# A change to a kernel

A Trainium2 kernel in raw Bass. Each change is traced through the code before it is run; then its result is given, and at the end why.

## The inputs

From the reference program:

~~~python
kernel_name = 'mk_recurrent_d1_jaxref_r8_f4af7a'
~~~

The reference program's inputs, by name, type and shape:

~~~text
L0_attn_x: float32 [4, 256, 512]
L0_attn_wq: float32 [512, 4096]
L0_attn_wk: float32 [512, 1024]
L0_attn_wv: float32 [512, 1024]
L0_attn_wo: float32 [4096, 512]
L0_ffn_w1: int32 [5504, 64]
L0_ffn_s1: float32 [11008]
L0_ffn_w2: int32 [5504, 64]
L0_ffn_s2: float32 [11008]
L0_ffn_w3: int32 [5504, 64]
L0_ffn_s3: float32 [11008]
~~~

## The kernel

This version passes the check below. Parts that the changes do not touch are left out, as marked.

~~~python
from contextlib import ExitStack
import numpy as np
import concourse.bass as bass
from concourse import mybir
B, SEQ, D = 4, 256, 512
HD, NQ, NKV = 128, 32, 8
GH = NQ // NKV
HALF = HD // 2
F = 1376
GROUP = 64
P = 128
TOK = B * SEQ
NT = TOK // P
DT = D // P
IT = 512
FT = -(-F // P)
FR = F - (FT - 1) * P
PK = DT * P
FP = FT * P
EPS = 1e-5
SM = float(HD) ** -0.5
NEG = -3.0e38
TOP = 3.0e38
RING = 5
CHUNKS = 6 + GH
ALL_W = CHUNKS * NKV
ALL_Y = NT * NKV
C_COS, C_SIN, C_MASK, C_ID, C_W = 0, SEQ, 2 * SEQ, 2 * SEQ + 4 * P, 2 * SEQ + 5 * P
def build(nc, x, wq, wk, wv, wo, w13, s13, w2, s2, const, shifts, side, out):
    f32, f32r, i32 = mybir.dt.float32, mybir.dt.float32r, mybir.dt.int32
    ALU, ACT = mybir.AluOpType, mybir.ActivationFunctionType
# ... lines 32 to 37 left out
    with ctx:
        def sb(name, shape, dt, at=ctx):
            return at.enter_context(nc.sbuf_tensor(name, shape, dt))
        def sem(name):
            return ctx.enter_context(nc.semaphore(name))
# ... lines 43 to 47 left out
        raw = sb("raw", [P, RING, D], f32)
        xh = sb("xh", [P, DT, TOK], f32r)
        xl = sb("xl", [P, DT, TOK], f32r)
        main = ctx.enter_context(ExitStack())
        ffn = ctx.enter_context(ExitStack())
        W13h = sb("W13h", [P, 2, 2, DT, P], f32r, ffn)
        W13l = sb("W13l", [P, 2, 2, DT, P], f32r, ffn)
        pk = sb("pk", [P, 2, 2, PK], i32, ffn)
        sc = sb("sc", [P, 2, 2, PK], f32, ffn)
        nib = sb("nib", [P, 2, PK], i32, ffn)
        W13 = sb("W13", [P, 2, PK], f32, ffn)
        act_h = sb("act_h", [P, 2, IT], f32, ffn)
        pk2 = sb("pk2", [P, 2, D], i32, ffn)
        sc2 = sb("sc2", [P, 2, D], f32, ffn)
        nib2 = sb("nib2", [P, D], i32, ffn)
        W2 = sb("W2", [P, 2, D], f32, ffn)
        shc = sb("shc", [P, 6], i32, ffn)
        warm = sb("warm", [P, 4], f32, ffn)
        sfirst = sb("sfirst", [2, 2, 2, PK], f32, ffn)
        sides = sb("sides", [2, P], f32, ffn)
        stat = sb("stat", [P, NT, 6], f32, ffn)
        mv = sb("mv", [P, NT, 2], f32, ffn)
        std = sb("std", [P, 4, NT], f32, ffn)
        early = ffn.enter_context(ExitStack())
        xn = sb("xn", [P, NT, D], f32, early)
        early.close()
        hh = sb("hh", [P, 4, TOK], f32r, ffn)
        hl = sb("hl", [P, 4, TOK], f32r, ffn)
        W2h = sb("W2h", [P, FT, D], f32r, ffn)
        W2l = sb("W2l", [P, FT, D], f32r, ffn)
        ffn.close()
        wih = sb("wih", [P, 6, DT, P], f32r, main)
        wil = sb("wil", [P, 6, DT, P], f32r, main)
        swap = sb("swap", [P, 2, IT], f32, main)
        vT = sb("vT", [P, IT], f32, main)
# ... lines 83 to 103 left out
        bank = [ctx.enter_context(nc.psum_tensor(f"bank{i}", [P, 512], f32)) for i in range(8)]
        S_B, PJ_B, T_B, O_B = bank[0:2], bank[2:4], bank[4:6], bank[6:8]
        X_B = (0, 1, 6, 7, 0, 1, 6, 7)
        F_B = (7, 6, 1, 0)
        const_in, id_in, shift_in, out_done = sem("const_in"), sem("id_in"), sem("shift_in"), sem("out_done")
        x_in = [sem(f"x_in{i}") for i in range(NT)]
        w13_in = [[sem(f"w13_in{i}{m}") for m in range(2)] for i in range(2)]
        w2_in = [sem(f"w2_in{i}") for i in range(2)]
        raw_in = [sem(f"raw_in{i}") for i in range(RING)]
# ... lines 113 to 117 left out
        nib2_done, W2_done, W2h_done, W2l_done = (
            sem("nib2_done"), sem("W2_done"), sem("W2h_done"), sem("W2l_done"))
        warm_set, sfirst_in, sfirst_ps = sem("warm_set"), sem("sfirst_in"), sem("sfirst_ps")
        ab_ps, silu_done, h_done, hh_done, hl_done = (
            sem("ab_ps"), sem("silu_done"), sem("h_done"), sem("hh_done"), sem("hl_done"))
# ... lines 123 to 136 left out
        def wait(eng, s, value):
            if isinstance(value, int) and value <= 0:
                return
            eng.wait_ge(s, value)
        def cnt(per, g, bp, c):
            return 2 * per * g + (per * bp + c)
        PARTS = ((0, 1), (2, 3), (4, 5, 6, 7))
        def part_of(i):
            return [i in tiles for tiles in PARTS].index(True)
        def turn(t, half):
            return 2 * half + t if t < 2 else 2 * t + half
        def second(ap):
            return ap.rearrange("p (b t n) -> p b t n", b=2, t=2)[:, :, 1, :]
        def spread(ap, *sizes):
            return ap.to_broadcast(list(sizes))
        block = ctx.enter_context(nc.Block())
        def wo_chunk(g, h):
            return CHUNKS * g + (6 + h)
        def in_chunk(g, c):
            return CHUNKS * g + c
        @block.sync
        def _(sp):
            def load_x(i):
                sp.dma_start(xn[:, i, :], x_v[:, i, :]).then_inc(x_in[i], 16)
            def load13(t, m):
                wait(sp, W13_done, 2 * t + m - 3)
                s = t % 2
                for half in range(2):
                    rows = slice(half * HALF, half * HALF + HALF)
                    sp.dma_start(pk[rows, s, m, :], w13[:, t, m, :]).then_inc(w13_in[s][m], 16)
                    if t > 1:
                        sp.dma_start(sc[rows, s, m, :], s13[half, t, m:m + 1, :].to_broadcast([HALF, PK])) \
                            .then_inc(w13_in[s][m], 16)
            def load2(t):
                wait(sp, W2_done, t - 1)
                sp.dma_start(pk2[:, t % 2, :], w2[t]).then_inc(w2_in[t % 2], 16)
                sp.dma_start(sc2[:, t % 2, :], s2[t]).then_inc(w2_in[t % 2], 16)
            load_x(0)
            load_x(1)
            load13(0, 0)
            load13(0, 1)
            load_x(2)
            load_x(3)
            load13(1, 0)
            for i in range(4, NT):
                load_x(i)
            load13(1, 1)
            for t in range(2, FT):
                for m in range(2):
                    load13(t, m)
                if t == 2:
                    sp.dma_start(cst[:, 0:C_ID], const[:, 0:C_ID]).then_inc(const_in, 16)
                load2(t - 2)
            load2(FT - 2)
            load2(FT - 1)
            def load_in(w, g, c):
                src = (wk_v, wv_v)[c][:, :, bass.ds(g * HD, HD)] if c < 2 else \
                    wq_v[:, :, bass.ds(g * (GH * HD) + (c - 2) * HD, HD)]
                s = w if isinstance(w, int) else c + CHUNKS
                sp.dma_start(raw[:, s % RING, :].rearrange("p (t n) -> p t n", t=DT), src) \
                    .then_inc(raw_in[s % RING], 16)
            for c in range(6):
                wait(sp, wl_done, c - RING + 1)
                load_in(c, 0, c)
            def group_loads(g, last):
                for h in range(GH):
                    wait(sp, wl_done, wo_chunk(g, h) - RING + 1)
                    sp.dma_start(raw[:, (6 + h) % RING, :], wo[bass.ds(g * (GH * HD) + h * HD, HD), :]) \
                        .then_inc(raw_in[(6 + h) % RING], 16)
                if not last:
                    for c in range(6):
                        wait(sp, wl_done, in_chunk(g + 1, c) - RING + 1)
                        load_in(None, g + 1, c)
            group_loads(0, False)
            with sp.Fori(1, NKV - 1) as g:
                group_loads(g, False)
            group_loads(NKV - 1, True)
            for t in range(NT):
                if t < RING:
                    sp.wait_ge(wl_done, ALL_W + t - RING + 1)
                else:
                    sp.wait_ge(rest_done, t - RING + 1)
                sp.dma_start(raw[:, (ALL_W + t) % RING, :], x_v[:, t, :]).then_inc(raw_in[(ALL_W + t) % RING], 16)
            for t in range(NT - 1):
                if t < NT - 2:
                    sp.wait_ge(final, t + 1)
                else:
                    sp.wait_ge(last_final, 1)
                sp.dma_start(out_v[:, t, :], gate[:, t, :]).then_inc(out_done, 16)
# ... lines 226 to 231 left out
        def _(pool):
            def w13_first(t, m):
                pool.wait_ge(W13h_done, 2 * t + m + 1)
                nc.gpsimd.tensor_tensor(W13l[:, t, m].rearrange("p t n -> p (t n)"), W13[:, m, :],
                                        W13h[:, t, m].rearrange("p t n -> p (t n)").bitcast(f32),
                                        ALU.subtract).then_inc(W13l_first, 1)
            def hid_lo(t, half):
                n = turn(t, half)
                pool.wait_ge(hh_done, n + 1)
                cols = slice(half * IT, half * IT + IT)
                nc.gpsimd.tensor_tensor(hl[:, t % 4, cols], act_h[:, n % 2, :], hh[:, t % 4, cols].bitcast(f32),
                                        ALU.subtract).then_inc(hl_done, 1)
            def w2_lo(t):
                pool.wait_ge(W2h_done, t + 1)
                nc.gpsimd.tensor_tensor(W2l[:, t, :], W2[:, t % 2, :], W2h[:, t, :].bitcast(f32),
                                        ALU.subtract).then_inc(W2l_done, 1)
# ... lines 248 to 261 left out
            def w_lo(w, slot, hi, lo):
                pool.wait_ge(wh_done, w + 1)
                nc.gpsimd.tensor_tensor(lo, raw[:, slot, :], hi.bitcast(f32), ALU.subtract).then_inc(wl_done, 1)
            def flat(ap):
                return ap.rearrange("p t n -> p (t n)")
            def lo_in(g, c):
                w_lo(in_chunk(g, c), c % RING, flat(wih[:, c]), flat(wil[:, c]))
            def lo_wo(g, h):
                w_lo(wo_chunk(g, h), (6 + h) % RING, woh[:, h, :], wol[:, h, :])
            def sin_part(g, bp, c):
                s = (5 * bp + c) % 2
                pool.wait_ge(swapped, cnt(5, g, bp, c + 1))
                v = swap[:, s, :].rearrange("p (b n) -> p b n", b=2)
                nc.gpsimd.tensor_tensor(v, v, spread(sin.unsqueeze(1), P, 2, SEQ), ALU.mult).then_inc(sin_done, 1)
                pool.wait_ge(sin_done, cnt(5, g, bp, c + 1))
                pool.wait_ge(cos_done, cnt(5, g, bp, c + 1))
                dst = q[:, c - 1, :] if c else k[:, bp, :]
                nc.gpsimd.tensor_tensor(dst, dst, swap[:, s, :], ALU.add).then_inc(rope_done, 1)
# ... lines 280 to 285 left out
            def near(g, bp, b):
                m = spread(keep.unsqueeze(1), P, GH, P)
                for p_, s_, out_ in ((ph, ph_done, ph), (pl, pl_done, pl)):
                    pool.wait_ge(s_, cnt(4, g, bp, 2 * b + 2))
                    wait(pool, o_ps, cnt(4, g, bp, 2 * b))
                    nc.gpsimd.tensor_tensor(out_[:, 2, :].rearrange("p (h n) -> p h n", h=GH),
                                            p_[:, 1, :].bitcast(f32).rearrange("p (h n) -> p h n", h=GH), m,
                                            ALU.mult).then_inc(kept, 1)
            def rest_product(t):
                pool.wait_ge(acc_done, 8 * (NKV - 2) + t + 1)
                pool.wait_ge(gate_done, NT)
                nc.gpsimd.tensor_tensor(acc[:, t, :], acc[:, t, :], gate[:, t, :], ALU.mult).then_inc(rest_mul, 1)
            def rest_sum(t):
                w = ALL_W + t
                pool.wait_ge(rest_mul, t + 1)
                pool.wait_ge(raw_in[w % RING], 16 * (w // RING + 1))
                nc.gpsimd.tensor_tensor(acc[:, t, :], acc[:, t, :], raw[:, w % RING, :], ALU.add) \
                    .then_inc(rest_done, 1)
            def add_rest(t):
                pool.wait_ge(acc_done, 8 * (NKV - 1) + t + 1)
                nc.gpsimd.tensor_tensor(gate[:, t, :], gate[:, t, :], acc[:, t, :], ALU.add).then_inc(final, 1)
# ... lines 307 to 347 left out
            def group(g, last=False):
                step(g, 0, last)
                step(g, 1, last)
# ... lines 351 to 368 left out
            group(NKV - 2)
            group(NKV - 1, True)
        @block.scalar
        def _(act):
            def root(part):
                act.wait_ge(ln_small, 6 * part + 1)
                cols = slice(PARTS[part][0], PARTS[part][-1] + 1)
                nc.scalar.activation(std[:, 1, cols], std[:, 0, cols], ACT.Sqrt).then_inc(std_done, 1)
            def norm(i):
                act.wait_ge(ln_small, 6 * part_of(i) + 6)
                nc.scalar.activation(xn[:, i, :], xn[:, i, :], ACT.Identity, bias=std[:, 0, i:i + 1],
                                     scale=std[:, 3, i:i + 1]).then_inc(xn_done, 1)
            def x_hi(i):
                act.wait_ge(xT_ps, i + 1)
                nc.scalar.activation(xh[:, :, i * P:(i + 1) * P],
                                     bank[X_B[i]][:, :].rearrange("p (t n) -> p t n", t=DT),
                                     ACT.Copy).then_inc(xh_done, 1)
            def w13_hi(t, m):
                act.wait_ge(W13_done, 2 * t + m + 1)
                if t > 1:
                    act.wait_ge(ab_ps, 2 * turn(t - 2, 1) + 2)
                nc.scalar.activation(W13h[:, t % 2, m].rearrange("p t n -> p (t n)"), W13[:, m, :],
                                     ACT.Copy).then_inc(W13h_done, 1)
            def silu(t, half):
                n = turn(t, half)
                act.wait_ge(ab_ps, 2 * n + 1)
                wait(act, hl_done, n - 1)
                nc.scalar.activation(act_h[:, n % 2, :], bank[2 + 2 * (n % 2)][:, :], ACT.Silu).then_inc(silu_done, 1)
            def hid_hi(t, half):
                n = turn(t, half)
                act.wait_ge(h_done, n + 1)
                wait(act, ffn_ps, NT * (t // 2 - 1))
                nc.scalar.activation(hh[:, t % 4, half * IT:half * IT + IT], act_h[:, n % 2, :],
                                     ACT.Copy).then_inc(hh_done, 1)
            def w2_hi(t):
                act.wait_ge(W2_done, t + 1)
                nc.scalar.activation(W2h[:, t, :], W2[:, t % 2, :], ACT.Copy).then_inc(W2h_done, 1)
            act.dma_start(sfirst[:, :, :, :], s13[:, 0:2, :, :]).then_inc(sfirst_in, 16)
            act.dma_start(sides[:, :], side).then_inc(sfirst_in, 16)
            act.dma_start(shc[:, :], shifts).then_inc(shift_in, 16)
            act.dma_start(ident, const[:, C_ID:C_ID + P]).then_inc(id_in, 16)
            act.wait_ge(warm_set, 1)
            nc.scalar.activation(warm[:, 1:2], warm[:, 0:1], ACT.Sqrt)
            root(0)
            norm(1)
            x_hi(0)
            w13_hi(0, 0)
            x_hi(1)
            w13_hi(0, 1)
            root(1)
            norm(3)
            x_hi(2)
            x_hi(3)
            w13_hi(1, 0)
            root(2)
            nc.scalar.activation(warm[:, 2:3], warm[:, 0:1], ACT.Silu)
            norm(5)
            norm(7)
            w13_hi(1, 1)
            x_hi(4)
            x_hi(5)
            silu(0, 0)
            x_hi(6)
            x_hi(7)
            hid_hi(0, 0)
            silu(1, 0)
            hid_hi(1, 0)
            silu(0, 1)
            hid_hi(0, 1)
            w13_hi(2, 0)
            w13_hi(2, 1)
            silu(1, 1)
            hid_hi(1, 1)
            w13_hi(3, 0)
            w13_hi(3, 1)
            w2_hi(0)
            for t in range(2, FT):
                silu(t, 0)
                hid_hi(t, 0)
                w2_hi(t - 1 if t < FT - 1 else t)
                if t == FT - 2:
                    w2_hi(t)
                silu(t, 1)
                hid_hi(t, 1)
                if t + 2 < FT:
                    w13_hi(t + 2, 0)
                    w13_hi(t + 2, 1)
            def w_hi(slot, use, hi):
                act.wait_ge(raw_in[slot], 16 * use)
                nc.scalar.activation(hi, raw[:, slot, :], ACT.Copy).then_inc(wh_done, 1)
            def hi_in(g, c):
                wait(act, proj_ps, cnt(6, g, -1, c + 1))
                w_hi(c % RING, 2 * g + (c // RING + 1), wih[:, c].rearrange("p t n -> p (t n)"))
            def hi_wo(g, h):
                wait(act, y_ps, 8 * g)
                w_hi((6 + h) % RING, 2 * g + ((6 + h) // RING + 1), woh[:, h, :])
            def halves(g, bp, c):
                a = 5 * bp + c
                act.wait_ge(proj_ps, cnt(6, g, bp, (c + 2 if c else 1)))
                wait(act, rope_done, cnt(5, g, bp, c - 1))
                src = PJ_B[(c + 1 if c else 0) % 2]
                nc.scalar.activation(swap[0:HALF, a % 2, :], src[HALF:P, :], ACT.Copy)
                nc.scalar.activation(swap[HALF:P, a % 2, :], src[0:HALF, :], ACT.Copy).then_inc(swapped, 1)
            def kq_hi(g, bp, c):
                act.wait_ge(rope_done, cnt(5, g, bp, c + 1))
                if c:
                    nc.scalar.activation(qh[:, c - 1], second(q[:, c - 1]), ACT.Copy).then_inc(khq_done, 1)
                else:
                    wait(act, scores_ps, cnt(8, g, bp, -8))
                    nc.scalar.activation(kh[:, bp, :], k[:, bp, :], ACT.Copy).then_inc(khq_done, 1)
            def v_out(g, bp):
                act.wait_ge(proj_ps, cnt(6, g, bp, 2))
                wait(act, v_ps, cnt(1, g, bp, 0))
                nc.scalar.activation(vT[:, :], PJ_B[1][:, :], ACT.Copy).then_inc(vT_done, 1)
            def v_hi(g, bp, t_bank):
                act.wait_ge(v_ps, cnt(1, g, bp, 1))
                wait(act, o_ps, cnt(4, g, bp, -4))
                wait(act, vdl_done, cnt(1, g, bp, 0))
                tiles = t_bank[:, :].rearrange("p (t n) -> p t n", n=HD)
                nc.scalar.activation(vd[:, :, :], tiles[:, 1::2, :], ACT.Copy)
                nc.scalar.activation(vh[:, bp, 0::2, :], tiles[:, 0::2, :], ACT.Copy).then_inc(vh_done, 1)
            def vd_hi(g, bp):
                act.wait_ge(vd_done, cnt(1, g, bp, 1))
                nc.scalar.activation(vh[:, bp, 1::2, :], vd[:, :, :], ACT.Copy).then_inc(vdh_done, 1)
            def exps(g, bp, b, h):
                s = 4 * b + h
                act.wait_ge(masked, cnt(8, g, bp, s + 1))
                for i, (c0, c1) in enumerate(((0, P), (P, 2 * P))):
                    e = nc.scalar.activation(probs[:, s, c0:c1], probs[:, s, c0:c1], ACT.Exp,
                                             bias=nmx[:, s, i:i + 1], scale=-1.0, accum_out=rsum[:, s, i:i + 1])
                e.then_inc(exp_done, 1)
            def weigh(g, bp, b, h):
                s = 4 * b + h
                act.wait_ge(rinv_done, cnt(8, g, bp, s + 1))
                for i, (c0, c1) in enumerate(((0, P), (P, 2 * P))):
                    m = nc.scalar.activation(probs[:, s, c0:c1], probs[:, s, c0:c1], ACT.Copy,
                                             scale=rinv[:, s, i:i + 1])
                m.then_inc(probs_done, 1)
            def p_hi(g, bp, b, r):
                j = 3 * b + r
                act.wait_ge(pT_ps, cnt(4, g, bp, 2 * b + r + 1))
                wait(act, o_ps, cnt(4, g, bp, 2 * b))
                nc.scalar.activation(ph[:, r, :], T_B[(5 * bp + j) % 2][:, :], ACT.Copy).then_inc(ph_done, 1)
            def o_hi(g, bp, j):
                act.wait_ge(o_ps, cnt(4, g, bp, j + 1))
                wait(act, y_ps, cnt(4, g, bp, j - 3))
                nc.scalar.activation(oh[:, j].rearrange("p h n -> p (h n)"), O_B[j % 2][:, :],
                                     ACT.Copy).then_inc(oh_done, 1)
# ... lines 517 to 519 left out
            def gates(tiles):
                for t in tiles:
                    act.wait_ge(ffn_read, 5 * NT + t + 1)
                    nc.scalar.activation(gate[:, t, :], gate[:, t, :], ACT.Silu).then_inc(gate_done, 1)
# ... lines 524 to 644 left out
            def group(g, last=False):
                step(g, 0, last)
                step(g, 1, last)
            first_step()
            step(0, 1, False)
            with act.Fori(1, NKV - 1) as g:
                group(g)
            group(NKV - 1, True)
        @block.vector
        def _(dve):
            def stats(i):
                dve.wait_ge(x_in[i], 16)
                nc.vector.bn_stats(stat[:, i, :], xn[:, i, :]).then_inc(stats_done, 1)
            def scales(part, between):
                tiles = PARTS[part]
                first, last = tiles[0], tiles[-1] + 1
                for i in tiles:
                    dve.wait_ge(stats_done, i + 1)
                    nc.vector.bn_aggr(mv[:, i, :], stat[:, i, :]).then_inc(mv_done, 1)
                dve.wait_ge(mv_done, last)
                v, r0, r, t = [std[:, n, first:last] for n in (0, 1, 2, 3)]
                nc.vector.tensor_scalar(v, mv[:, first:last, 1], EPS, None, ALU.add).then_inc(ln_small, 1)
                between()
                dve.wait_ge(std_done, part + 1)
                nc.vector.reciprocal(r, r0).then_inc(ln_small, 1)
                dve.wait_ge(ln_small, 6 * part + 2)
                nc.vector.tensor_tensor(t, r, r, ALU.mult).then_inc(ln_small, 1)
                dve.wait_ge(ln_small, 6 * part + 3)
                nc.vector.scalar_tensor_tensor(out=r0, in0=t, scalar=-0.5, in1=v, op0=ALU.mult,
                                               op1=ALU.mult).then_inc(ln_small, 1)
                dve.wait_ge(ln_small, 6 * part + 4)
                nc.vector.scalar_tensor_tensor(out=t, in0=r0, scalar=1.5, in1=r, op0=ALU.add,
                                               op1=ALU.mult).then_inc(ln_small, 1)
                dve.wait_ge(ln_small, 6 * part + 5)
                nc.vector.scalar_tensor_tensor(out=v, in0=mv[:, first:last, 0], scalar=-1.0, in1=t, op0=ALU.mult,
                                               op1=ALU.mult).then_inc(ln_small, 1)
            def norm_here(i):
                dve.wait_ge(ln_small, 6 * part_of(i) + 5)
                nc.vector.tensor_scalar(xn[:, i, :], xn[:, i, :], mv[:, i, 0:1], std[:, 3, i:i + 1],
                                        ALU.subtract, ALU.mult).then_inc(xn_here, 1)
            def x_lo(i):
                dve.wait_ge(xh_done, i + 1)
                cols = slice(i * P, (i + 1) * P)
                nc.vector.tensor_tensor(xl[:, :, cols], bank[X_B[i]][:, :].rearrange("p (t n) -> p t n", t=DT),
                                        xh[:, :, cols].bitcast(f32), ALU.subtract).then_inc(xl_done, 1)
            def nib13(t, m):
                s = t % 2
                dve.wait_ge(w13_in[s][m], 64 * (t // 2) + 32)
                wait(dve, W13_done, 2 * t + m)
                nc.vector.tensor_scalar(nib[:, m, :], pk[:, s, m, :], shc[:, 4:5], shc[:, 5:6],
                                        ALU.logical_shift_left, ALU.arith_shift_right).then_inc(nib_done, 1)
            def scale13(t, m):
                s = t % 2
                if t < 2:
                    dve.wait_ge(sfirst_ps, 2 * t + m + 1)
                if 1 <= t <= 2:
                    dve.wait_ge(W13l_first, 2 * t + m - 1)
                dve.wait_ge(nib_done, 2 * t + m + 1)
                scale = bank[2 + 2 * t + m][:, :] if t < 2 else sc[:, s, m, :]
                nc.vector.tensor_tensor(W13[:, m, :], nib[:, m, :], scale, ALU.mult).then_inc(W13_done, 1)
            def dequant13(t, m):
                nib13(t, m)
                scale13(t, m)
            def w13_lo(t, m):
                dve.wait_ge(W13h_done, 2 * t + m + 1)
                nc.vector.tensor_tensor(W13l[:, t % 2, m].rearrange("p t n -> p (t n)"), W13[:, m, :],
                                        W13h[:, t % 2, m].rearrange("p t n -> p (t n)").bitcast(f32),
                                        ALU.subtract).then_inc(W13l_done, 1)
            def hid(t, half):
                n = turn(t, half)
                dve.wait_ge(silu_done, n + 1)
                dve.wait_ge(ab_ps, 2 * n + 2)
                nc.vector.tensor_tensor(act_h[:, n % 2, :], act_h[:, n % 2, :], bank[3 + 2 * (n % 2)][:, :],
                                        ALU.mult).then_inc(h_done, 1)
            def dequant2(t):
# ... lines 720 to 726 left out
                dve.wait_ge(nib2_done, 2 * t + 1)
                nc.vector.tensor_scalar(nib2[:, :], nib2[:, :], 28, None, ALU.arith_shift_right) \
                    .then_inc(nib2_done, 1)
                dve.wait_ge(nib2_done, 2 * t + 2)
                wait(dve, W2l_done, t - 1)
                nc.vector.tensor_tensor(W2[:, s, :], nib2[:, :], sc2[:, s, :], ALU.mult).then_inc(W2_done, 1)
            def ffn_add(u, tiles=range(NT)):
                for i in tiles:
                    dve.wait_ge(ffn_ps, 8 * u + (i + 1))
                    src = bank[F_B[i % 4]][:, :]
                    if u == 0:
                        nc.vector.tensor_copy(gate[:, i, :], src).then_inc(ffn_read, 1)
                    else:
                        dve.wait_ge(ffn_read, 8 * u + (i - 7))
                        nc.vector.tensor_tensor(gate[:, i, :], gate[:, i, :], src, ALU.add).then_inc(ffn_read, 1)
            nc.vector.memset(warm[:, :], 1.0).then_inc(warm_set, 1)
            stats(0)
            stats(1)
            dve.wait_ge(shift_in, 16)
            scales(0, lambda: nib13(0, 0))
            norm_here(0)
            scale13(0, 0)
            stats(2)
            x_lo(0)
            stats(3)
            x_lo(1)
            dequant13(0, 1)
            scales(1, lambda: nib13(1, 0))
            norm_here(2)
            scale13(1, 0)
            stats(4)
            x_lo(2)
            x_lo(3)
            stats(5)
            stats(6)
            stats(7)
            scales(2, lambda: nib13(1, 1))
            norm_here(4)
            norm_here(6)
            scale13(1, 1)
            x_lo(4)
            x_lo(5)
            hid(0, 0)
            x_lo(6)
            x_lo(7)
            dequant13(2, 0)
            hid(1, 0)
            dequant13(2, 1)
            hid(0, 1)
            w13_lo(2, 0)
            w13_lo(2, 1)
            dequant13(3, 0)
            dequant13(3, 1)
            hid(1, 1)
            w13_lo(3, 0)
            w13_lo(3, 1)
            dequant2(0)
            for t in range(2, FT):
                if t + 2 < FT:
                    dequant13(t + 2, 0)
                hid(t, 0)
                if t + 2 < FT:
                    dequant13(t + 2, 1)
                dequant2(t - 1 if t < FT - 1 else t)
                if t == FT - 2:
                    dequant2(t)
# ... lines 793 to 804 left out
            def cos_part(g, bp, c):
                dve.wait_ge(swapped, cnt(5, g, bp, c + 1))
                if c == 0:
                    wait(dve, scores_ps, cnt(8, g, bp, -8))
                dst = q[:, c - 1, :] if c else k[:, bp, :]
                nc.vector.tensor_tensor(dst.rearrange("p (b n) -> p b n", b=2),
                                        PJ_B[(c + 1 if c else 0) % 2][:, :].rearrange("p (b n) -> p b n", b=2),
                                        spread(cos.unsqueeze(1), P, 2, SEQ), ALU.mult).then_inc(cos_done, 1)
            def kq_lo(g, bp, c):
                dve.wait_ge(khq_done, cnt(5, g, bp, c + 1))
                if c:
                    nc.vector.tensor_tensor(ql[:, c - 1], second(q[:, c - 1]), qh[:, c - 1].bitcast(f32),
                                            ALU.subtract).then_inc(klq_done, 1)
                else:
                    nc.vector.tensor_tensor(kl[:, bp, :], k[:, bp, :], kh[:, bp, :].bitcast(f32),
                                            ALU.subtract).then_inc(klq_done, 1)
            def masking(g, bp, b, h0, heads=2):
                wait(dve, pT_ps, cnt(4, g, bp, 2 * b - 2))
                for h in range(h0, h0 + heads):
# ... lines 824 to 830 left out
                    for i, (src, add) in enumerate(((own, causal), (both, plain))):
                        m = nc.vector.tensor_tensor_reduce(
                            out=probs[:, s, i * P:(i + 1) * P], in0=src, in1=add, scale=-SM, scalar=TOP,
                            op0=ALU.add, op1=ALU.min, accum_out=nmx[:, s, i:i + 1])
                    m.then_inc(masked, 1)
            def inverse(g, bp, b, h):
                s = 4 * b + h
                dve.wait_ge(exp_done, cnt(8, g, bp, s + 1))
                nc.vector.reciprocal(rinv[:, s, :], rsum[:, s, :]).then_inc(rinv_done, 1)
            def both(g, bp, b, h0):
                s = 4 * b + h0
                dve.wait_ge(exp_done, cnt(8, g, bp, s + 2))
                nc.vector.reciprocal(rinv[:, s:s + 2, :], rsum[:, s:s + 2, :]).then_inc(rinv_done, 2)
                dve.wait_ge(rinv_done, cnt(8, g, bp, s + 2))
                v = probs[:, s:s + 2, :].rearrange("p h (t n) -> p (h t) n", t=2)
                w = rinv[:, s:s + 2, :].rearrange("p h t -> p (h t)").unsqueeze(2)
                nc.vector.tensor_tensor(v, v, spread(w, P, 4, P), ALU.mult).then_inc(probs_done, 2)
            def p_lo(g, bp, b, r):
                dve.wait_ge(ph_done, cnt(4, g, bp, 2 * b + r + 1))
                nc.vector.tensor_tensor(pl[:, r, :], T_B[(5 * bp + 3 * b + r) % 2][:, :], ph[:, r, :].bitcast(f32),
                                        ALU.subtract).then_inc(pl_done, 1)
            def v_lo(g, bp, t_bank):
                tiles = t_bank[:, :].rearrange("p (t n) -> p t n", n=HD)
                dve.wait_ge(vh_done, cnt(1, g, bp, 1))
                nc.vector.tensor_tensor(vd[:, :, :], vd[:, :, :], tiles[:, 0::2, :], ALU.subtract).then_inc(vd_done, 1)
                nc.vector.tensor_tensor(vl[:, bp, 0::2, :], tiles[:, 0::2, :], vh[:, bp, 0::2, :].bitcast(f32),
                                        ALU.subtract).then_inc(vl_done, 1)
            def vd_lo(g, bp):
                dve.wait_ge(vdh_done, cnt(1, g, bp, 1))
                nc.vector.tensor_tensor(vl[:, bp, 1::2, :], vd[:, :, :], vh[:, bp, 1::2, :].bitcast(f32),
                                        ALU.subtract).then_inc(vdl_done, 1)
            def o_lo(g, bp, j):
                dve.wait_ge(oh_done, cnt(4, g, bp, j + 1))
                nc.vector.tensor_tensor(ol[:, j].rearrange("p h n -> p (h n)"), O_B[j % 2][:, :],
                                        oh[:, j].rearrange("p h n -> p (h n)").bitcast(f32),
                                        ALU.subtract).then_inc(ol_done, 1)
            def accumulate(g, bp, t):
                dve.wait_ge(y_ps, cnt(4, g, bp, t + 1))
                wait(dve, acc_done, cnt(4, g, bp, t - 7))
                a, o = acc[:, 4 * bp + t, :], O_B[t % 2][:, :]
                if isinstance(g, int) and g == 0:
                    nc.vector.tensor_copy(a, o).then_inc(acc_done, 1)
                else:
                    nc.vector.tensor_tensor(a, a, o, ALU.add).then_inc(acc_done, 1)
            def finish(bp, t):
                n = 4 * bp + t
                dve.wait_ge(y_ps, cnt(4, NKV - 1, bp, t + 1))
                dve.wait_ge(rest_done, n + 1)
                nc.vector.tensor_tensor(gate[:, n, :], O_B[t % 2][:, :], gate[:, n, :], ALU.mult).then_inc(acc_done, 1)
                if n == NT - 2:
                    dve.wait_ge(acc_done, 8 * (NKV - 1) + n + 1)
                    nc.vector.tensor_tensor(gate[:, n, :], gate[:, n, :], acc[:, n, :], ALU.add) \
                        .then_inc(last_final, 1)
            def finish_last():
                n = NT - 1
                dve.wait_ge(y_ps, cnt(4, NKV - 1, 1, 4))
                dve.wait_ge(rest_done, NT)
                for half in range(2):
                    cols = slice(half * D // 2, (half + 1) * D // 2)
                    nc.vector.tensor_tensor(gate[:, n, cols], O_B[1][:, cols], gate[:, n, cols], ALU.mult) \
                        .then_inc(acc_done, 1)
                    dve.wait_ge(acc_done, ALL_Y + half)
                    nc.vector.tensor_tensor(gate[:, n, cols], gate[:, n, cols], acc[:, n, cols], ALU.add) \
                        .then_inc(last_final, 1)
# ... lines 895 to 1018 left out
            def group(g, last=False):
                step(g, 0, last)
                step(g, 1, last)
            first_step()
            step(0, 1, False)
            with dve.Fori(1, NKV - 1) as g:
                group(g)
            group(NKV - 1, True)
        @block.tensor
        def _(pe):
            def three(out_, pairs, ahead=None):
                n = len(pairs)
                for i, (sh, sl, mh, ml) in enumerate(pairs):
                    if ahead and i in ahead:
                        ahead[i]()
                    nc.tensor.matmul(out_, sh, mh, start=(i == 0), stop=False)
                    nc.tensor.matmul(out_, sh, ml, start=False, stop=False)
                    m = nc.tensor.matmul(out_, sl, mh, start=False, stop=(i == n - 1))
                return m
            def x_turn(i):
                pe.wait_ge(xn_done if i % 2 else xn_here, i // 2 + 1)
                wait(pe, xl_done, i - 3)
                for d in range(DT):
                    m = nc.tensor.transpose(bank[X_B[i]][:, d * P:(d + 1) * P], xn[:, i, d * P:(d + 1) * P], ident)
                m.then_inc(xT_ps, 1)
            def w13_mult(t, half, m, ahead=None):
                n, s = turn(t, half), t % 2
                wait(pe, h_done, n - 1)
                if t < 2:
                    pe.wait_ge(xl_done, 4 * half + 4)
                    pe.wait_ge(W13l_first, 2 * t + m + 1)
                else:
                    pe.wait_ge(W13l_done, 2 * t + m - 3)
                cols = slice(half * IT, half * IT + IT)
                three(bank[2 + 2 * (n % 2) + m][:, :],
                      [(W13h[:, s, m, d, :], W13l[:, s, m, d, :], xh[:, d, cols], xl[:, d, cols])
                       for d in range(DT)], ahead).then_inc(ab_ps, 1)
            def w13_start(m, part, ahead=None):
                cols = slice(2 * part * P, (2 * part + 2) * P)
                pe.wait_ge(W13l_first, m + 1)
                pe.wait_ge(xl_done, 2 * part + 2)
                i = three(bank[2 + m][:, cols],
                          [(W13h[:, 0, m, d, :], W13l[:, 0, m, d, :], xh[:, d, cols], xl[:, d, cols])
                           for d in range(DT)], ahead)
                if part:
                    i.then_inc(ab_ps, 1)
            def w13_tile(t):
                for half in range(2):
                    for m in range(2):
                        w13_mult(t, half, m)
            def w2_mult(u, pair, tiles=range(NT)):
                pe.wait_ge(W2l_done, 2 * u + len(pair))
                pe.wait_ge(hl_done, 4 * u + 2 * len(pair))
                for i in tiles:
                    wait(pe, ffn_read, 8 * u + (i - 3))
                    cols = slice(i * P, (i + 1) * P)
                    three(bank[F_B[i % 4]][:, :],
                          [(hh[:, (2 * u + e) % 4, cols], hl[:, (2 * u + e) % 4, cols], W2h[:, 2 * u + e, :],
                            W2l[:, 2 * u + e, :]) for e in pair]).then_inc(ffn_ps, 1)
            def scale_rows(t, m):
                nc.tensor.matmul(bank[2 + 2 * t + m][:, :], sides[:, :], sfirst[:, t, m, :], start=True,
                                 stop=True).then_inc(sfirst_ps, 1)
            pe.wait_ge(sfirst_in, 32)
            scale_rows(0, 0)
            scale_rows(0, 1)
            pe.wait_ge(id_in, 16)
            x_turn(0)
            x_turn(1)
            scale_rows(1, 0)
            w13_start(0, 0)
            scale_rows(1, 1)
            w13_start(1, 0, {2: lambda: x_turn(2), 3: lambda: x_turn(3)})
            w13_start(0, 1)
            w13_start(1, 1)
            w13_mult(1, 0, 0, {2: lambda: x_turn(4), 3: lambda: x_turn(5)})
            x_turn(6)
            x_turn(7)
            w13_mult(1, 0, 1)
            for t in range(2):
                w13_mult(t, 1, 0)
                w13_mult(t, 1, 1)
            w13_tile(2)
            for u in range(FT // 2 - 1):
                w13_tile(2 * u + 3)
                w2_mult(u, (0, 1))
                w13_tile(2 * u + 4)
            w2_mult(FT // 2 - 1, (0, 1), range(4))
            def project(g, bp, c, ahead=None):
                if bp == 0:
                    pe.wait_ge(wl_done, in_chunk(g, c) + 1)
                if c == 3:
                    wait(pe, vT_done, cnt(1, g, bp, 1))
                else:
                    r = {0: -1, 1: 0, 2: 1, 4: 2, 5: 3}[c]
                    wait(pe, cos_done, cnt(5, g, bp, r))
                cols = slice(bp * IT, bp * IT + IT)
                three(PJ_B[c % 2][:, :],
                      [(wih[:, c, d, :], wil[:, c, d, :], xh[:, d, cols], xl[:, d, cols])
                       for d in range(DT)], ahead).then_inc(proj_ps, 1)
            def v_turn(g, bp, t_bank):
                pe.wait_ge(vT_done, cnt(1, g, bp, 1))
                for t in range(IT // P):
                    i = nc.tensor.transpose(t_bank[:, t * P:(t + 1) * P], vT[:, t * P:(t + 1) * P], ident)
                i.then_inc(v_ps, 1)
            def scores(g, bp, b, h):
                s = 4 * b + h
                if b == 0:
                    pe.wait_ge(rope_done, cnt(5, g, bp, h + 2))
                wait(pe, masked, cnt(8, g, bp, s - 1))
                c = b * SEQ
                nc.tensor.matmul(S_B[s % 2][:, 0:P], q[:, h, c:c + P], k[:, bp, c:c + P], start=True, stop=True)
                if b == 0:
                    pe.wait_ge(klq_done, cnt(5, g, bp, h + 2))
                three(S_B[s % 2][:, P:3 * P], [(qh[:, h, b, :], ql[:, h, b, :], kh[:, bp, c:c + SEQ],
                                                kl[:, bp, c:c + SEQ])]).then_inc(scores_ps, 1)
            def p_turn(g, bp, b, r, last):
# ... lines 1135 to 1137 left out
                if j == 4:
                    if last:
                        pe.wait_ge(pl_done, cnt(4, g, bp, 1))
                    else:
                        pe.wait_ge(vl_done, cnt(1, g, bp, 2))
                else:
                    wait(pe, pl_done, cnt(4, g, bp, {0: -1, 1: 0, 3: 2}[j]))
                    if j == 1:
                        pe.wait_ge(vl_done, cnt(1, g, bp, 1))
                for h in range(GH):
                    i = nc.tensor.transpose(T_B[(5 * bp + j) % 2][:, h * P:(h + 1) * P],
                                            probs[:, 4 * b + h, r * P:(r + 1) * P], ident)
                i.then_inc(pT_ps, 1)
            def attend(g, bp, b, late=False):
                pe.wait_ge(vl_done, cnt(1, g, bp, 1))
                pe.wait_ge(vdl_done, cnt(1, g, bp, 1))
                for t in range(2):
                    j = 2 * b + t
                    if b == 0:
                        wait(pe, acc_done, cnt(4, g, bp, t - 1))
                    else:
                        pe.wait_ge(ol_done, cnt(4, g, bp, t + 1))
                    if late:
# ... lines 1161 to 1173 left out
                    m.then_inc(o_ps, 1)
            def out_project(g, bp, t, early=False, ahead=None):
                pe.wait_ge(ol_done, cnt(4, g, bp, t + 1 if t > 1 or early else t + 3))
                if t > 1:
                    pe.wait_ge(acc_done, cnt(4, g, bp, t - 1))
                if bp == 0 and t == 0:
                    pe.wait_ge(wl_done, wo_chunk(g, GH - 1) + 1)
                three(O_B[t % 2][:, :], [(oh[:, t, h, :], ol[:, t, h, :], woh[:, h, :], wol[:, h, :])
                                         for h in range(GH)], ahead).then_inc(y_ps, 1)
            pe.wait_ge(h_done, 2 * FT)
            project(0, 0, 0)
# ... lines 1185 to 1201 left out
                def turned():
                    p_turn(0, 0, 0, 0, False)
                    p_turn(0, 0, 0, 1, False)
# ... lines 1205 to 1266 left out
                    def first_two():
                        scores(ng, nbp, 1, 0)
                        scores(ng, nbp, 1, 1)
# ... lines 1270 to 1275 left out
            def group(g, last=False):
                step(g, 0, last)
                step(g, 1, last)
# ... lines 1279 to 1283 left out
def constants():
    inv = (np.float32(10000.0) ** (-np.arange(HALF, dtype=np.float32) / np.float32(HALF))).astype(np.float32)
    ang = np.arange(SEQ, dtype=np.float32)[None, :] * inv[:, None]
    cos, sin = np.cos(ang), np.sin(ang)
    c = np.zeros((P, C_W), np.float32)
    c[:, C_COS:C_COS + SEQ] = np.concatenate([cos, cos])
    c[:, C_SIN:C_SIN + SEQ] = np.concatenate([-sin, sin])
    i, j = np.arange(P)[:, None], np.arange(P)[None, :]
    for n, block in enumerate((np.where(j <= i, 0.0, NEG), np.zeros((P, P)), j > i, i <= j)):
        c[:, C_MASK + n * P:C_MASK + (n + 1) * P] = block
    c[:, C_ID:C_ID + P] = np.eye(P)
    return c
def laid13(ws, ss):
    w = np.zeros((HALF, FT, 2, DT, P), np.int32)
    s = np.zeros((2, FT, 2, DT, P), np.float32)
    for m in range(2):
        wm, sm = ws[m].reshape(F, DT, HALF).transpose(2, 1, 0), ss[m].reshape(F, DT, 2).transpose(2, 1, 0)
        for t in range(FT):
            n = min(P, F - t * P)
            w[:, t, m, :, :n] = wm[:, :, t * P:t * P + n]
            s[:, t, m, :, :n] = sm[:, :, t * P:t * P + n]
    return w.reshape(HALF, FT, 2, PK), s.reshape(2, FT, 2, PK)
def laid2(w, s):
    flat = np.arange(D)[None, :] * F + np.arange(F)[:, None]
    wt, st = np.zeros((FP, D), np.int32), np.zeros((FP, D), np.float32)
    wt[:F] = w[flat // P, flat % GROUP]
    st[:F] = s[flat // GROUP]
    return wt.reshape(FT, P, D), st.reshape(FT, P, D)
def shift_counts():
    first = (np.arange(4)[None, :] * F + np.arange(P)[:, None]) % P < GROUP
    half = np.concatenate([np.where(np.arange(P)[:, None] < HALF, 24, 28), np.full((P, 1), 28)], axis=1)
    return np.concatenate([np.where(first, 24, 28), half], axis=1).astype(np.int32)
def kernel(**inputs):
# ... lines 1317 to 1322 left out
    w13, s13 = laid13((own["L0_ffn_w1"], own["L0_ffn_w3"]), (own["L0_ffn_s1"], own["L0_ffn_s3"]))
    w2, s2 = laid2(own["L0_ffn_w2"], own["L0_ffn_s2"])
    arrays, args = {}, []
    for name, a in [(n, own["L0_attn_" + n]) for n in ("x", "wq", "wk", "wv", "wo")] + [
# ... lines 1327 to 1330 left out
        args.append(nc.dram_tensor(f"in_{name}", a.shape, _mybir.dt.from_np(a.dtype), kind="ExternalInput").ap())
    args.append(nc.dram_tensor("out_0", (B, SEQ, D), _mybir.dt.float32, kind="ExternalOutput").ap())
# ... lines 1333 to 1336 left out
~~~

## The check

Each version is built for the chip and then run in the instruction-level simulator with its race detector on. The run must end, and the outputs must be finite and agree with the reference within bounds. A version can fail by a data race, a semaphore race, a deadlock, NaN or inf, wrong values, a read of memory that it has not written, or a refusal by the build. The simulator fills memory that was never written with NaN and refuses most reads of bytes that still belong to an earlier tile.

## Change 1, to the kernel above

~~~diff
--- before.py
+++ after.py
@@ -63,7 +63,8 @@
         W2 = sb("W2", [P, 2, D], f32, ffn)
         shc = sb("shc", [P, 6], i32, ffn)
         warm = sb("warm", [P, 4], f32, ffn)
-        sfirst = sb("sfirst", [2, 2, 2, PK], f32, ffn)
+        sfirst = sb("sfirst", [2, 2, PK], f32, ffn)
+        spare = sb("spare", [P, 2, PK], f32, ffn)
         sides = sb("sides", [2, P], f32, ffn)
         stat = sb("stat", [P, NT, 6], f32, ffn)
         mv = sb("mv", [P, NT, 2], f32, ffn)
@@ -164,7 +165,7 @@
                 for half in range(2):
                     rows = slice(half * HALF, half * HALF + HALF)
                     sp.dma_start(pk[rows, s, m, :], w13[:, t, m, :]).then_inc(w13_in[s][m], 16)
-                    if t > 1:
+                    if t:
                         sp.dma_start(sc[rows, s, m, :], s13[half, t, m:m + 1, :].to_broadcast([HALF, PK])) \
                             .then_inc(w13_in[s][m], 16)
             def load2(t):
@@ -174,9 +175,9 @@
             load_x(0)
             load_x(1)
             load13(0, 0)
-            load13(0, 1)
             load_x(2)
             load_x(3)
+            load13(0, 1)
             load13(1, 0)
             for i in range(4, NT):
                 load_x(i)
@@ -403,7 +404,7 @@
             def w2_hi(t):
                 act.wait_ge(W2_done, t + 1)
                 nc.scalar.activation(W2h[:, t, :], W2[:, t % 2, :], ACT.Copy).then_inc(W2h_done, 1)
-            act.dma_start(sfirst[:, :, :, :], s13[:, 0:2, :, :]).then_inc(sfirst_in, 16)
+            act.dma_start(sfirst[:, :, :], s13[:, 0, :, :]).then_inc(sfirst_in, 16)
             act.dma_start(sides[:, :], side).then_inc(sfirst_in, 16)
             act.dma_start(shc[:, :], shifts).then_inc(shift_in, 16)
             act.dma_start(ident, const[:, C_ID:C_ID + P]).then_inc(id_in, 16)
@@ -414,17 +415,17 @@
             x_hi(0)
             w13_hi(0, 0)
             x_hi(1)
-            w13_hi(0, 1)
             root(1)
             norm(3)
             x_hi(2)
             x_hi(3)
+            w13_hi(0, 1)
             w13_hi(1, 0)
+            w13_hi(1, 1)
             root(2)
             nc.scalar.activation(warm[:, 2:3], warm[:, 0:1], ACT.Silu)
             norm(5)
             norm(7)
-            w13_hi(1, 1)
             x_hi(4)
             x_hi(5)
             silu(0, 0)
@@ -689,18 +690,18 @@
                                         xh[:, :, cols].bitcast(f32), ALU.subtract).then_inc(xl_done, 1)
             def nib13(t, m):
                 s = t % 2
-                dve.wait_ge(w13_in[s][m], 64 * (t // 2) + 32)
+                dve.wait_ge(w13_in[s][m], 64 * (t // 2) + 32 * (1 + s))
                 wait(dve, W13_done, 2 * t + m)
                 nc.vector.tensor_scalar(nib[:, m, :], pk[:, s, m, :], shc[:, 4:5], shc[:, 5:6],
                                         ALU.logical_shift_left, ALU.arith_shift_right).then_inc(nib_done, 1)
             def scale13(t, m):
                 s = t % 2
-                if t < 2:
-                    dve.wait_ge(sfirst_ps, 2 * t + m + 1)
+                if t == 0:
+                    dve.wait_ge(sfirst_ps, m + 1)
                 if 1 <= t <= 2:
                     dve.wait_ge(W13l_first, 2 * t + m - 1)
                 dve.wait_ge(nib_done, 2 * t + m + 1)
-                scale = bank[2 + 2 * t + m][:, :] if t < 2 else sc[:, s, m, :]
+                scale = sc[:, s, m, :] if t else bank[2 + m][:, :]
                 nc.vector.tensor_tensor(W13[:, m, :], nib[:, m, :], scale, ALU.mult).then_inc(W13_done, 1)
             def dequant13(t, m):
                 nib13(t, m)
@@ -750,20 +751,18 @@
             x_lo(0)
             stats(3)
             x_lo(1)
-            dequant13(0, 1)
-            scales(1, lambda: nib13(1, 0))
+            scales(1, lambda: nib13(0, 1))
             norm_here(2)
-            scale13(1, 0)
-            stats(4)
+            scale13(0, 1)
             x_lo(2)
             x_lo(3)
-            stats(5)
-            stats(6)
-            stats(7)
-            scales(2, lambda: nib13(1, 1))
+            dequant13(1, 0)
+            dequant13(1, 1)
+            for i in range(4, NT):
+                stats(i)
+            scales(2, lambda: None)
             norm_here(4)
             norm_here(6)
-            scale13(1, 1)
             x_lo(4)
             x_lo(5)
             hid(0, 0)
@@ -1053,13 +1052,13 @@
                 three(bank[2 + 2 * (n % 2) + m][:, :],
                       [(W13h[:, s, m, d, :], W13l[:, s, m, d, :], xh[:, d, cols], xl[:, d, cols])
                        for d in range(DT)], ahead).then_inc(ab_ps, 1)
-            def w13_start(m, part, ahead=None):
+            def w13_start(m, part):
                 cols = slice(2 * part * P, (2 * part + 2) * P)
                 pe.wait_ge(W13l_first, m + 1)
                 pe.wait_ge(xl_done, 2 * part + 2)
                 i = three(bank[2 + m][:, cols],
                           [(W13h[:, 0, m, d, :], W13l[:, 0, m, d, :], xh[:, d, cols], xl[:, d, cols])
-                           for d in range(DT)], ahead)
+                           for d in range(DT)])
                 if part:
                     i.then_inc(ab_ps, 1)
             def w13_tile(t):
@@ -1075,25 +1074,24 @@
                     three(bank[F_B[i % 4]][:, :],
                           [(hh[:, (2 * u + e) % 4, cols], hl[:, (2 * u + e) % 4, cols], W2h[:, 2 * u + e, :],
                             W2l[:, 2 * u + e, :]) for e in pair]).then_inc(ffn_ps, 1)
-            def scale_rows(t, m):
-                nc.tensor.matmul(bank[2 + 2 * t + m][:, :], sides[:, :], sfirst[:, t, m, :], start=True,
+            def scale_rows(m):
+                nc.tensor.matmul(bank[2 + m][:, :], sides[:, :], sfirst[:, m, :], start=True,
                                  stop=True).then_inc(sfirst_ps, 1)
             pe.wait_ge(sfirst_in, 32)
-            scale_rows(0, 0)
-            scale_rows(0, 1)
+            scale_rows(0)
+            scale_rows(1)
             pe.wait_ge(id_in, 16)
             x_turn(0)
             x_turn(1)
-            scale_rows(1, 0)
             w13_start(0, 0)
-            scale_rows(1, 1)
-            w13_start(1, 0, {2: lambda: x_turn(2), 3: lambda: x_turn(3)})
+            x_turn(2)
+            x_turn(3)
             w13_start(0, 1)
+            w13_start(1, 0)
             w13_start(1, 1)
-            w13_mult(1, 0, 0, {2: lambda: x_turn(4), 3: lambda: x_turn(5)})
-            x_turn(6)
+            w13_mult(1, 0, 0)
+            w13_mult(1, 0, 1, {1: lambda: x_turn(4), 2: lambda: x_turn(5), 3: lambda: x_turn(6)})
             x_turn(7)
-            w13_mult(1, 0, 1)
             for t in range(2):
                 w13_mult(t, 1, 0)
                 w13_mult(t, 1, 1)
~~~

### Trace

1. The diff, hunk by hunk.
   - Allocation: `sfirst` shrinks from `[2, 2, 2, PK]` to `[2, 2, PK]`, and an unused `spare` `[P, 2, PK]` follows it.
   - `load13`: the `sc` load now also runs for t = 1 (slot 1, semaphores `w13_in[1][m]`).
   - SP order: `load13(0, 1)` moves behind `load_x(2)` and `load_x(3)`.
   - ACT: the `sfirst` DMA takes only t = 0. `w13_hi(0, 1)` moves after `x_hi(3)`, and `w13_hi(1, 1)` moves before `root(2)`.
   - DVE helpers: `nib13` has a new threshold; `scale13` uses PSUM only for t = 0.
   - DVE order: nibbles, scales and `stats(4..7)` are rearranged.
   - PE: `w13_start` loses `ahead`, `scale_rows` loses t, and the order of `x_turn`, `w13_start` and `w13_mult` changes (banks 0 to 7).

2. Space. Old `sfirst`: 2·2·512·4 = 8192 bytes per partition. New: 4096 for `sfirst` plus 4096 for `spare`. The total and every later address are unchanged. `spare` is neither read nor written.

3. Does the `sfirst` DMA fill what is read? `sfirst[:, :, :]` is [2, 2, 512] and `s13[:, 0, :, :]` is [2, 2, 512]. `pe.wait_ge(sfirst_in, 32)` covers this DMA and `sides`, each adding 16. `scale_rows(m)` reads `sfirst[:, m, :]`, which is inside the written bytes.

4. Counts on `w13_in`. Each m has its own semaphore. Slot 0: t = 0 adds two DMAs, 32; t = 2 adds four, reaching 96; t = 4 reaches 160. The wait `64 * (t // 2) + 32 * (1 + s)` gives 32, 96, 160. Slot 1: t = 1 adds 64, t = 3 reaches 128; the wait gives 64 and 128. Each is the full total.
   Could a later load's increments satisfy an earlier wait? The Trainium skill warns that DMAs in flight on one semaphore can do that when the wait is below the full sum. `load13(2, m)` first waits `W13_done >= 1 + m`, which is `scale13(0, m)`, itself behind the 32. `load13(3, m)` waits `3 + m`, which is `scale13(1, m)`, behind the 64. No overlap between turns is possible.

5. First write and reuse of `sc[:, 1, m, :]`. The two half-row DMAs at t = 1 cover rows 0 to 127, and `nib13(1, m)` waits for 64 before `scale13(1, m)`, which is later on DVE and also waits `nib_done`. The t = 3 overwrite waits for `W13_done >= 3 + m`, so the read has finished. The operand is the SBUF form already taken for t > 1, with at most SBUF inputs on DVE.

6. Shared counters after the reordering. `nib_done` is raised by nib13(0,0), (0,1) inside `scales(1)`, (1,0), (1,1): values 1 to 4 match `2 * t + m + 1`. `W13_done` runs (0,0), (0,1), (1,0), (1,1), and `W13h_done` on ACT has the same order. `stats_done` runs 0 to 7 in order; `scales(1)` waits for 3 and 4, `scales(2)` for 5 to 8.
   Does anything overwrite `nib` or `W13` early? nib13(1,0) waits `W13_done >= 2`, past the read of `nib[:, 0]`. scale13(1,0) waits `W13l_first >= 1` and scale13(1,1) waits 2; pool's W13l follows ACT's W13h, so both readers of `W13[:, m]` are finished.

7. PSUM banks 2 to 5. `scale_rows(0)` and `(1)` write banks 2 and 3. scale13(0,m) reads bank 2+m after `sfirst_ps >= m + 1`. `w13_start(m, ...)` overwrites bank 2+m only after `W13l_first >= m + 1`, which follows `W13_done` through ACT and pool. While DVE reads bank 3, PE may run w13_start(0,0) in bank 2 and transposes in 6 and 7: different banks. Banks 4 and 5 now receive nothing before `w13_mult(1, 0, m)`, which has start=True.
   The two parts of bank 2 are separate groups on columns 0:256 and 256:512. Part 0 is finished before part 1 starts; a start clears bits and not data, by the Trainium skill's PSUM page, so part 0 survives. `ab_ps` counts: start(0,1) gives 1, start(1,1) gives 2, w13_mult(1,0,0) gives 3, (1,0,1) gives 4. Both halves of bank 2 are complete at 1, of bank 3 at 2, so `silu(0, 0)` and `hid(0, 0)` hold.

8. Transposes. `X_B` sends tiles 2 and 3 to banks 6, 7; 4 and 5 to 0, 1; 6 and 7 to 6, 7. `wait(pe, xl_done, i - 3)` gives 1, 2, 3, 4 for tiles 4 to 7, so x_lo of the earlier tile, and x_hi before it, have read the bank. The transposes placed inside w13_mult(1,0,1) go to banks 0, 1, 6 while that group accumulates in bank 5; its bits are untouched.

9. Is there a cycle? The engines are walked together.
   - Part 0: DVE reaches norm_here(0) and scale13(0,0); ACT does root(0), norm(1); PE has already issued both `scale_rows` and turns tiles 0 and 1. ACT x_hi(0), w13_hi(0,0), x_hi(1); DVE x_lo(0), x_lo(1).
   - Part 1: DVE issues v of `scales(1)`, `ln_small` = 7, then nib13(0,1) (needs only DMA and W13_done 1). ACT root(1) is next in its queue, so std_done = 2 arrives and `ln_small` reaches 12. norm(3) and norm_here(2) follow.
   - PE passes w13_start(0,0) with `W13l_first` 1 and `xl_done` 2, then x_turn(2), x_turn(3). scale13(0,1) does not depend on them. ACT x_hi(2), x_hi(3), w13_hi(0,1); DVE x_lo(2), x_lo(3), dequant13(1,0).
   - dequant13(1,1) waits `W13l_first >= 2`, from w13_hi(0,1), whose `W13_done >= 2` is already met. Then W13_done = 4 lets w13_hi(1,1) pass, so ACT reaches root(2), while DVE reaches `scales(2)`.
   - PE: start(0,1) needs `xl_done` 4, start(1,0) needs `W13l_first` 2, w13_mult(1,0,0) and (1,0,1) need 3 and 4. None of these depends on tiles 4 to 7. x_turn(4) then needs norm_here(4), x_turn(5) norm(5), x_turn(6) norm_here(6), all issued with no wait on PE after part 2's statistics.
   - ACT x_hi(4), x_hi(5), silu(0,0) with ab_ps 1; DVE x_lo(4), x_lo(5), hid(0,0). x_turn(7) needs norm(7) and `xl_done` 4. All advance.
   Pool's order of calls is left out; its printed `w13_first` waits only on `W13h_done`, whose order is kept.

10. Does `hh`, which is allocated over the closed `xn`, get written while `xn` is still needed? Both are 16 KiB. The first `hid_hi(0, 0)` on ACT follows x_hi(7), which waits `xT_ps >= 8`: every transpose has read `xn`. The moved stats(4..7) and norms precede those transposes through `ln_small`, so this closes too.

11. Tables and values. Scales of t = 1 now come by `s13[half, 1, m]` broadcast over 64 rows per half, the same form as for t > 1; the `sides` matmul is kept for t = 0. `w13_mult(1, 0, ...)` waits `xl_done >= 4`, matching columns 0:512.

12. Weighing. No fault is met on any printed path. The riskiest new access is the DVE read of `sc[:, 1, m, :]` at t = 1, closed by `dve.wait_ge(w13_in[s][m], 64 * (t // 2) + 32 * (1 + s))`, which needs all four DMAs. The remaining risk lies in the pool's unprinted order. The forecast is a pass.

Verdict before the run: it passes the check (chance of passing: 93 in 100).

### Result

The version passed the check. It also gave the right result on a Trainium2 chip.

## Why change 1 passed

A near version read memory that it had not written, or went out of bounds:

~~~text
RuntimeError: Attempt to read data for sbuf tensor hh (id: 30) accessed memory that's potentially conflicting with
  - vl (line 40, 
~~~

From that version to this one:

~~~diff
--- before.py
+++ after.py
@@ -65,4 +65,5 @@
         warm = sb("warm", [P, 4], f32, ffn)
         sfirst = sb("sfirst", [2, 2, PK], f32, ffn)
+        spare = sb("spare", [P, 2, PK], f32, ffn)
         sides = sb("sides", [2, P], f32, ffn)
         stat = sb("stat", [P, NT, 6], f32, ffn)
~~~

The easiest place to break was the allocation, not the schedule. The `ffn` tensors share their bytes with the `main` tensors allocated after `ffn.close()`, so the start of `hh` decides which later tensor lies over it. Old `sfirst` took 2·2·512·4 = 8192 bytes per partition; the new one takes 2·512·4 = 4096. The line `spare = sb("spare", [P, 2, PK], f32, ffn)` adds 2·512·4 = 4096, so `hh` and everything allocated after it stay where the passing kernel had them.

The near version differs only by lacking that line. There `hh` starts 4096 bytes lower, and its message names a read of `hh` in bytes "potentially conflicting with" `vl`. Likely the reader is a late `w2_mult`, in lines left out, after `v_lo` or `vd_lo` has written `vl`. No printed wait makes the `vl` writes follow the last `hh` reads; in the passing kernel the layout protected them. The rule, from the code and the message, is that bytes reused across engines, as here, need either separate addresses or something that orders the new writes after the old reads, such as a wait.

The rest holds by its counts: `64 * (t // 2) + 32 * (1 + s)` asks 64 for t = 1, all four DMAs.

The trace in hindsight. The forecast was right. Step 2 decided it: 4096 plus 4096 equals the old 8192, so later addresses do not move; the near run confirms that this padding matters. The trace did not say what the padding protects, and step 12 ranked the `sc` read at t = 1 as riskiest without weighing the overlap of `hh` and `vl`. Recounted, the thresholds of step 4, the counters of steps 6 and 7, the banks of step 8 and the 16 KiB sizes of step 10 agree with the code. Step 9 left the pool's call order open, as those lines are left out; the pass settles that doubt for the simulator, and the stated chip run gave the right result.

To carry over. When a buffer shrinks in a stack whose bytes later tensors reuse, check whether every later address moves and whether a late read then falls on a newer tensor; a tensor that nothing reads or writes may be the padding that prevents it.
